# A change to a kernel

A Trainium2 kernel in Tile for eight cores. Each change is traced through the code before it is run; then its result is given, and at the end why.

## The inputs

From the reference program:

~~~python
kernel_name = 'mk_adj_preln_d2_adj_128_77babb'
~~~

The reference program's inputs, by name, type and shape, before any split over the cores:

~~~text
x: bfloat16 [8, 2048, 128]
adj: bfloat16 [2048, 2048]
L0_gnn_Theta1: bfloat16 [640, 128]
L0_gnn_bias: bfloat16 [128]
L1_gnn_w: bfloat16 [128, 128]
L1_gnn_a_src: bfloat16 [128]
L1_gnn_a_dst: bfloat16 [128]
~~~

## The kernel

This version passes the check below.

~~~python
from concourse import mybir, bass, libnrt
A = mybir.AluOpType
AF = mybir.ActivationFunctionType
BF = mybir.dt.bfloat16
F32 = mybir.dt.float32
E = mybir.EngineType
NB = 16
EPS = 1e-5
SAFE = 13.0
def input_shard_spec():
    return {"x": (("core_a", "core_b", "hbm"), None, None)}
def route(arm, dst_rank):
    lg = arm.logical - arm.logical % 8 + dst_rank
    lg %= libnrt.TRN2_NUM_CORES_PER_NODE
    pd = libnrt.logical_to_physical_core_id(lg, arm.node_id_4, trn_type="TRN2")
    ps = arm.pa.phys
    pa = libnrt.PhysicalAddress.from_phys(pd)
    assert pd // 8 == ps // 8
    return pa, libnrt.get_dma_mask_from_physical(ps, pd)
def arrivals(arm, dst_rank):
    n = 0
    base = arm.logical - arm.logical % 8
    pd = libnrt.logical_to_physical_core_id((base + dst_rank) % 128, arm.node_id_4, trn_type="TRN2")
    for r in range(1, 8):
        ps = libnrt.logical_to_physical_core_id((base + r) % 128, arm.node_id_4, trn_type="TRN2")
        n += libnrt.get_dma_mask_from_physical(ps, pd).bit_count()
    return n
def kernel(tc, ins, outs):
    nc = tc.nc
    x, adj = ins["x"], ins["adj"]
    out = outs[0]
    pid = nc.partition_id()
    def rows(ap):
        return ap.rearrange("(c p t) f -> p c t f", c=4, t=4)
    evd = nc.dram_tensor("evd", [4, 8, 128, 512], BF)
    groups = [list(range(8))]
    with tc.sbuf_pool(name="sb", bufs=1) as sb, tc.sbuf_pool(name="wk", bufs=3) as wk, \
            tc.psum_pool(name="pp", bufs=2) as pp:
        xs = sb.tile([128, NB, 128], BF, name="xs")
        adjs = sb.tile([128, NB, 2048], BF, name="adjs")
        a = [adjs[:, k, :] for k in range(NB)]
        a2 = [adjs[:, 2 * k:2 * k + 2, :].rearrange("p a b -> p (a b)") for k in range(NB // 2)]
        th = sb.tile([128, 5, 128], BF, name="th")
        wext = sb.tile([128, 129], BF, name="wext")
        bias = sb.tile([128, 128], BF, name="bias")
        nc.vector.memset(bias[:], 0.0)
        zer = sb.tile([128, 512], BF, name="zer")
        nc.vector.memset(zer[:], 0.0)
        one0 = sb.tile([128, 128], BF, name="one0")
        nc.vector.memset(one0[:], 0.0)
        nc.vector.memset(one0[0:1, :], 1.0)
        asd = sb.tile([128, 2, 128], BF, name="asd")
        for c in range(4):
            nc.sync.dma_start(out=xs[:, 4 * c:4 * c + 4, :], in_=rows(x[0])[:, c])
        av = rows(adj)
        for k in range(NB):
            nc.sync.dma_start(out=a[k], in_=av[:, k // 4, k % 4])
            if k == 6:
                nc.sync.dma_start(out=bias[0:1, :], in_=ins["L0_gnn_bias"].rearrange("(a f) -> a f", a=1))
                nc.sync.dma_start(out=th[:], in_=ins["L0_gnn_Theta1"].rearrange("(m f) o -> f m o", m=5))
        nc.sync.dma_start(out=wext[:, 0:128], in_=ins["L1_gnn_w"][:, :])
        nc.sync.dma_start(out=asd[:, 0, :], in_=ins["L1_gnn_a_src"].rearrange("(a f) -> a f", a=1).to_broadcast([128, 128]))
        nc.sync.dma_start(out=asd[:, 1, :], in_=ins["L1_gnn_a_dst"].rearrange("(a f) -> a f", a=1).to_broadcast([128, 128]))
        idn = sb.tile([128, 128], BF, name="idn")
        nc.gpsimd.memset(idn[:], 0.0)
        nc.gpsimd.affine_select(out=idn[:], in_=idn[:], pattern=[[-1, 128]], compare_op=A.not_equal,
                                fill=1.0, base=0, channel_multiplier=1)
        mone = sb.tile([128, 1], F32, name="mone")
        nc.gpsimd.memset(mone[:], -1.0)
        epst = sb.tile([128, 1], F32, name="epst")
        nc.gpsimd.memset(epst[:], EPS)
        def layernorm(src, dst, nd):
            n = src.shape[1]
            st = wk.tile([128, 4, 6], F32, name="st")
            mv = wk.tile([128, 4, 2], F32, name="mv")
            for t in range(n):
                nc.vector.bn_stats(st[:, t, :], src[:, t, :])
                nc.vector.bn_aggr(mv[:, t, :], st[:, t, :])
            rs = wk.tile([128, 4], F32, name="rs")
            nc.scalar.activation(rs[:, 0:n], mv[:, 0:n, 1], AF.Ln, bias=epst[:])
            nc.scalar.activation(rs[:, 0:n], rs[:, 0:n], AF.Exp, scale=-0.5)
            if nd < n:
                nm = wk.tile([128, 4], F32, name="nm")
                nc.vector.scalar_tensor_tensor(nm[:, nd:n], mv[:, nd:n, 0], -1.0, rs[:, nd:n], A.mult, A.mult)
            if nd:
                tmp = wk.tile([128, 4, 128], BF, name="lnt", bufs=2)
                for t in range(nd):
                    nc.vector.tensor_scalar(tmp[:, t, :], src[:, t, :], mv[:, t, 0:1], rs[:, t:t + 1], A.subtract, A.mult)
                nc.vector.tensor_scalar(dst[:, 0:nd, :], tmp[:, 0:nd, :], 0.0, None, A.max)
            for t in range(nd, n):
                nc.scalar.activation(dst[:, t, :], src[:, t, :], AF.Relu, bias=nm[:, t:t + 1], scale=rs[:, t:t + 1])
        nc.scalar.preload_act_table_set("natural_log_exp_and_others")
        h0 = [sb.tile([128, 4, 128], BF, name=f"h0_{c}") for c in range(4)]
        h0T = [sb.tile([128, 8, 128], BF, name=f"h0T_{c}") for c in range(2)]
        with tc.manual_schedule(engines={mybir.EngineType.Activation}):
            for c in range(4):
                layernorm(xs[:, 4 * c:4 * c + 4, :], h0[c][:], 4 if c == 0 else 2)
        t24 = wk.tile([128, 128], F32, name="t24", bufs=1)
        nc.vector.tensor_tensor(t24[:], th[:, 2, :], th[:, 4, :], A.add)
        thA = sb.tile([128, 128], BF, name="thA")
        nc.vector.tensor_tensor(thA[:], th[:, 0, :], t24[:], A.subtract)
        thB = sb.tile([128, 128], BF, name="thB")
        nc.vector.tensor_tensor(thB[:], th[:, 1, :], th[:, 3, :], A.add)
        thC = sb.tile([128, 128], BF, name="thC")
        nc.vector.tensor_scalar(thC[:], t24[:], 2.0, None, A.mult)
        mB = [sb.tile([128, NB, 512], BF, name=f"mB{jc}") for jc in range(4)]
        wv = [a[k].rearrange("p (c q t) -> p c t q", c=4, t=4) for k in range(NB)]
        p1T = [sb.tile([128, 512], BF, name=f"p1T{c}") for c in range(4)]
        p1v = [p1T[c][:].rearrange("p (q t) -> p t q", t=4) for c in range(4)]
        xb = sb.tile([128, NB, 128], BF, name="xb")
        with tc.psum_pool(name="p1", bufs=1) as p1:
            acc = [p1.tile([128, 512], F32, name=f"acc{q}") for q in range(4)]
            for w in range(10):
                nc.tensor.matmul(acc[w % 4][:], lhsT=zer[:, 0:128], rhs=zer[:], start=True, stop=True)
            for k in range(NB):
                for q in range(4):
                    nc.tensor.matmul(acc[q][:], lhsT=h0[k // 4][:, k % 4, :], rhs=a[k][:, 512 * q:512 * q + 512],
                                     start=(k == 0), stop=(k == NB - 1))
                if k in (9, 10):
                    h = k - 9
                    pt = pp.tile([128, 8, 128], BF, name="pt")
                    for j in range(8):
                        nc.tensor.transpose(pt[:, j, :], h0[2 * h + j // 4][:, j % 4, :], idn[:])
                    nc.scalar.copy(h0T[h][:], pt[:])
                if k in (11, 12, 13, 14):
                    c = k - 11
                    px = pp.tile([128, 4, 128], F32, name="px", tag="pz")
                    for t in range(4):
                        nc.tensor.matmul(px[:, t, :], lhsT=h0T[c // 2][:, 4 * (c % 2) + t, :], rhs=thA[:], start=(t == 0), stop=False,
                                         skip_group_check=True)
                        nc.tensor.matmul(px[:, t, :], lhsT=one0[:], rhs=bias[:], start=False, stop=True, skip_group_check=True)
                    nc.scalar.copy(xb[:, 4 * c:4 * c + 4, :], px[:])
            ms = tc.manual_schedule(engines={E.PE, E.DVE, E.Activation, E.Pool})
            ms.__enter__()
            evac = [nc.vector.tensor_copy, nc.scalar.copy]
            Z = h0
            pz = [None] * 4
            def zB(c):
                pz[c] = pp.tile([128, 4, 128], F32, name="pz") if c < 2 else p1.tile([128, 4, 128], F32, name=f"pz{c}", tag=f"acc{c - 2}")
                for t in range(4):
                    nc.tensor.matmul(pz[c][:, t, :], lhsT=h0T[c // 2][:, 4 * (c % 2) + t, :], rhs=thB[:], start=(t == 0), stop=False,
                                     skip_group_check=True)
            def zC(c):
                for t in range(4):
                    nc.tensor.matmul(pz[c][:, t, :], lhsT=p1v[c][:, t, :], rhs=thC[:], start=False, stop=True,
                                     skip_group_check=True)
                evac[c != 2](Z[c][:], pz[c][:])
            cc_cm = tc.collective(replica_groups=groups, shared_outs=[m[:] for m in mB] + [evd[:, :, :, :]], sems=9)
            cc = cc_cm.__enter__()
            mo = [sb.tile([128, 8, 128], BF, name=f"mo{jc}") for jc in range(4)]
            own = [adjs[:, bass.ds(2 * pid + b, 1), :].rearrange("p a (c q t) -> p c t (a q)", c=4, t=4) for b in range(2)]
            def bcast(jc):
                pt = pp.tile([128, 8, 128], BF, name="pt")
                for j in range(8):
                    nc.tensor.transpose(pt[:, j, :], own[j // 4][:, jc, j % 4, :], idn[:])
                nc.vector.tensor_scalar(mo[jc][:], pt[:], 0.0, None, A.is_gt)
                cc.remote_dma_broadcast_einops(mB[jc][:].rearrange("p (r b) f -> p r (b f)", b=2), mo[jc][:].rearrange("p a b -> p (a b)"),
                                               remote_sem=cc.sems[jc], repeat="R p f -> S p R f")
            zB(0)
            zB(1)
            for q in range(4):
                evac[q % 2](p1T[q][:], acc[q][:])
            bcast(0)
            bcast(1)
            zC(0)
            zC(1)
            zB(2)
            zB(3)
            zC(2)
            zC(3)
        wa = sb.tile([128, 2], F32, name="wa")
        for q in range(2):
            tmp = wk.tile([128, 128], F32, name="wtmp", bufs=1)
            nc.vector.tensor_tensor(tmp[:], wext[:, 0:128], asd[:, q, :], A.mult)
            nc.vector.reduce_sum(wa[:, q:q + 1], tmp[:], axis=mybir.AxisListType.X)
        wsb = sb.tile([128, 128], BF, name="wsb")
        nc.vector.memset(wsb[:], 1.0)
        wsq = sb.tile([128, 4], BF, name="wsq")
        nc.vector.tensor_tensor(wsq[:, 0:2], wa[:], wa[:], A.mult)
        safe = sb.tile([128, 1], F32, name="safe")
        unsafe = sb.tile([128, 1], mybir.dt.int32, name="unsafe")
        flag = []
        def guard():
            pf = pp.tile([128, 2], F32, name="pf", tag="pt")
            nc.tensor.matmul(pf[:], lhsT=wsb[:], rhs=wsq[:, 0:2], start=True, stop=True)
            nc.vector.reduce_sum(safe[:], pf[:], axis=mybir.AxisListType.X)
            nc.vector.tensor_scalar(safe[:], safe[:], SAFE, None, A.is_le)
            nc.vector.tensor_scalar(unsafe[:], safe[:], -1.0, 1.0, A.mult, A.add)
            nc.vector.tensor_scalar(wa[:], wa[:], safe[:], None, A.mult)
            nc.vector.tensor_scalar(wext[:, 0:128], wext[:, 0:128], safe[:], None, A.mult)
            nc.vector.tensor_copy(wext[:, 128:129], wa[:, 1:2])
            nc.vector.tensor_scalar(wsb[:], wsb[:], wa[:, 0:1], None, A.mult)
            flag.append(nc.values_load(unsafe[0:1, 0:1], min_val=0, max_val=1))
        x1all = sb.tile([128, NB, 128], F32, name="x1")
        x1 = [x1all[:, 4 * c:4 * c + 4, :] for c in range(4)]
        hh = [sb.tile([128, 4, 129], BF, name=f"hh{c}") for c in range(4)]
        dq = [sb.tile([128, 4], F32, name=f"dq{c}") for c in range(4)]
        dv = [sb.tile([128, 4], F32, name=f"dv{c}") for c in range(4)]
        r = sb.tile([128, 4, 512], BF, name="r")
        h2T = [p1T[c][:].rearrange("p (a b) -> p a b", a=4) for c in range(4)]
        pzs, lns, sd = {}, {}, {}
        def hop2(g, lo, hi):
            c, h = g // 2, g % 2
            if lo == 0:
                pzs[g] = pp.tile([128, 2, 128], F32, name="pz")
            for m in range(lo, hi):
                t, k = 2 * h + m // 17, m % 17
                o = pzs[g][:, m // 17, :]
                if k < NB:
                    nc.tensor.matmul(o, lhsT=wv[k][:, c, t, :], rhs=Z[k // 4][:, k % 4, :], start=(k == 0), stop=False)
                else:
                    nc.tensor.matmul(o, lhsT=idn[:], rhs=xb[:, 4 * c + t, :], start=False, stop=True)
        def xv(g):
            return x1[g // 2][:, 2 * (g % 2):2 * (g % 2) + 2, :]
        def post1(g):
            nc.vector.scalar_tensor_tensor(xv(g), pzs[g][:], 0.0, xs[:, 2 * g:2 * g + 2, :], A.max, A.add)
            st = wk.tile([128, 4, 6], F32, name="st")
            mv = wk.tile([128, 4, 2], F32, name="mv")
            for t in range(2):
                nc.vector.bn_stats(st[:, t, :], xv(g)[:, t, :])
            for t in range(2):
                nc.vector.bn_aggr(mv[:, t, :], st[:, t, :])
            rs = wk.tile([128, 4], F32, name="rs")
            lns[g] = mv, rs
        def post1b(g):
            mv, rs = lns[g]
            nc.scalar.activation(rs[:, 0:2], mv[:, 0:2, 1], AF.Ln, bias=epst[:])
            nc.scalar.activation(rs[:, 0:2], rs[:, 0:2], AF.Exp, scale=-0.5)
        def post2(g):
            mv, rs = lns[g]
            nm = wk.tile([128, 4], F32, name="nm")
            nc.vector.scalar_tensor_tensor(nm[:, 0:2], mv[:, 0:2, 0], -1.0, rs[:, 0:2], A.mult, A.mult)
            h2 = wk.tile([128, 2, 128], BF, name="h2", bufs=3)
            for t in range(2):
                nc.scalar.activation(h2[:, t, :], xv(g)[:, t, :], AF.Relu, bias=nm[:, t:t + 1], scale=rs[:, t:t + 1])
            lns[g] = h2
        def post3(g):
            c, h = g // 2, g % 2
            pt = pp.tile([128, 2, 128], BF, name="pt")
            for t in range(2):
                nc.tensor.transpose(pt[:, t, :], lns[g][:, t, :], idn[:])
            nc.scalar.copy(h2T[c][:, 2 * h:2 * h + 2, :], pt[:])
        def post4(g):
            c, h = g // 2, g % 2
            b = slice(2 * h, 2 * h + 2)
            ps = pp.tile([128, 258], F32, name="ps", tag="pt")
            for t in range(2):
                nc.tensor.matmul(ps[:, 256 + t:257 + t], lhsT=h2T[c][:, 2 * h + t, :], rhs=wext[:, 128:129], start=True, stop=True)
            nc.tensor.matmul(ps[:, 0:256], lhsT=wsb[:], rhs=h2T[c][:, b, :].rearrange("p a b -> p (a b)"), start=True, stop=True)
            ph = pp.tile([128, 2, 128], F32, name="ph", tag="pt")
            for t in range(2):
                nc.tensor.matmul(ph[:, t, :], lhsT=h2T[c][:, 2 * h + t, :], rhs=wext[:, 0:128], start=True, stop=True)
            nc.scalar.activation(dq[c][:, b], ps[:, 256:258], AF.Exp, scale=0.8)
            nc.scalar.activation(r[:, c, 256 * h:256 * h + 256], ps[:, 0:256], AF.Exp, scale=0.8)
            nc.scalar.activation(dv[c][:, b], ps[:, 256:258], AF.Exp, scale=0.2)
            sd[g] = ph
        def post5(g, act=False):
            c, h = g // 2, g % 2
            for t in range(2):
                o, v = hh[c][:, 2 * h + t, 0:128], dv[c][:, 2 * h + t:2 * h + t + 1]
                if act or t == 1:
                    nc.scalar.activation(o, sd[g][:, t, :], AF.Copy, scale=v)
                else:
                    nc.vector.tensor_scalar(o, sd[g][:, t, :], v, None, A.mult)
            nc.scalar.copy(hh[c][:, 2 * h:2 * h + 2, 128], dv[c][:, 2 * h:2 * h + 2])
        spare = []
        def ts(jc, ics, b0=0, b1=4, h=None):
            ni = len(ics)
            if h is None:
                if spare:
                    tt = spare.pop()
                elif ni == 2:
                    tt = wk.tile([128, 4096], BF, name="tw", bufs=1)[:]
                else:
                    tt = wk.tile([128, 2048], BF, name="tt", bufs=3)[:]
                tt = tt[:, 0:2048 * ni].rearrange("p (i j b) -> p i j b", i=4 * ni, j=4)
                h = {"tt": tt}
                for n, ic in enumerate(ics):
                    h[ic] = mB[jc][:, 4 * ic:4 * ic + 4, :].rearrange("p i (j b) -> p i j b", j=4), tt[:, 4 * n:4 * n + 4]
            rr = r[:, ics[0]:ics[-1] + 1, :].rearrange("p a (i b) -> p (a i) b", b=128)
            for t in range(b0, b1):
                nc.vector.tensor_scalar(h["tt"][:, :, t, :], rr, dq[jc][:, t:t + 1], 1.0, A.mult, A.max)
            return h
        zed = {}
        def zs(jc, ics, b0=0, b1=4, h=None):
            h = ts(jc, ics, 0, 0) if h is None else h
            for t in range(b0, b1):
                nc.scalar.activation(h["tt"][:, :, t, :], r[:, ics[0]:ics[-1] + 1, :].rearrange("p a (i b) -> p (a i) b", b=128),
                                     AF.Relu, scale=dq[jc][:, t:t + 1], bias=mone[:])
            for ic in ics:
                zed[jc, ic] = h[ic][1]
            return h
        def tm(h, ic, eng=None, b=slice(0, 4), z=False, i=slice(0, 4)):
            m, w = h[ic][0][:, i, b], h[ic][1][:, i, b]
            (eng or nc.vector).tensor_tensor(w if z else m, m, w, A.mult)
        def P(jc, jb, ic, ib):
            return mB[jc][:, 4 * ic + ib, 128 * jb:128 * jb + 128]
        pg = {}
        done = {}
        def gat(ic, jcs, p2, half=(0, 1)):
            if ic not in pg:
                pool, tag = [(p2, "pg0"), (p2, "pg1"), (pp, "pz"), (pp, "pt")][ic]
                pg[ic] = [pool.tile([128, 2, 129], F32, name=f"pg{ic}_{h}", tag=tag) for h in range(2)]
                done[ic] = [0, 0]
            for jc in jcs:
                jc, z = jc if isinstance(jc, tuple) else (jc, False)
                for h in half:
                    done[ic][h] += 1
                for jb in range(4):
                    for t in range(4):
                        if t // 2 in half:
                            n = done[ic][t // 2]
                            nc.tensor.matmul(pg[ic][t // 2][:, t % 2, :], lhsT=zed[jc, ic][:, t, jb, :] if z else P(jc, jb, ic, t),
                                             rhs=hh[jc][:, jb, :], start=(n == 1 and jb == 0 and t % 2 == 0),
                                             stop=(n == (4 if ic < 2 else 6) and jb == 3), skip_group_check=True)
        res = {}
        tmps = {}
        def fin1(ic):
            tmps[ic] = wk.tile([128, 4, 128], F32, name="fint", bufs=1)
            rc = wk.tile([128, 4], F32, name="rc")
            for h in range(2):
                nc.vector.reciprocal(rc[:, 2 * h:2 * h + 2], pg[ic][h][:, :, 128])
                for t in range(2):
                    b = 2 * h + t
                    nc.scalar.activation(tmps[ic][:, b, :], pg[ic][h][:, t, 0:128], AF.Copy, scale=rc[:, b:b + 1])
        def slow():
            wide = a2
            d, e = [wide[k].bitcast(F32) for k in range(2)]
            ng, ar = wide[2][:, 0:2048], wide[2][:, 2048:4096]
            hs = wide[3][:, 0:2048].rearrange("p (k f) -> p k f", f=128)
            pe = wide[3][:, 2048:4096]
            pT = wide[4][:, 0:2048].rearrange("p (k f) -> p k f", f=128)
            w0, wr, ones = [wide[4][:, 2048 + 128 * n:2176 + 128 * n] for n in range(3)]
            aa = wide[4][:, 2432:2688].rearrange("p (q f) -> p q f", q=2)
            ws = wide[4][:, 2688:2689]
            v2 = wide[4][:, 2816:4096].bitcast(F32)
            tmp, wv2, sc, mx = v2[:, 0:128], v2[:, 128:130], v2[:, 130:130 + NB], v2[:, 150:152]
            nc.sync.dma_start(out=w0, in_=ins["L1_gnn_w"][:, :])
            for q, n in enumerate(["L1_gnn_a_src", "L1_gnn_a_dst"]):
                nc.sync.dma_start(out=aa[:, q, :], in_=ins[n].rearrange("(a f) -> a f", a=1).to_broadcast([128, 128]))
                nc.vector.tensor_tensor(tmp, w0, aa[:, q, :], A.mult)
                nc.vector.reduce_sum(wv2[:, q:q + 1], tmp, axis=mybir.AxisListType.X)
            nc.vector.tensor_copy(ws, wv2[:, 0:1])
            nc.vector.memset(ones, 1.0)
            nc.vector.tensor_scalar(wr, ones, wv2[:, 1:2], None, A.mult)
            for c in range(4):
                p = pp.tile([128, 4, 128], F32, name="pd", tag="pt")
                nc.tensor.matmul(p[:].rearrange("p a b -> p (a b)"), lhsT=wr, rhs=h2T[c][:, :, :].rearrange("p a b -> p (a b)"), start=True, stop=True)
                nc.vector.tensor_copy(d.rearrange("p (c q t) -> p c t q", c=4, t=4)[:, c], p[:])
                p = pp.tile([128, 4, 128], F32, name="pd", tag="pt")
                for t in range(4):
                    nc.tensor.matmul(p[:, t, :], lhsT=h2T[c][:, t, :], rhs=w0, start=True, stop=True)
                nc.vector.tensor_copy(hs[:, 4 * c:4 * c + 4, :], p[:])
            pv = pe.rearrange("p (c q t) -> p c t q", c=4, t=4)
            p = pp.tile([128, NB], F32, name="pc", tag="pt")
            for k in range(NB):
                nc.tensor.matmul(p[:, k:k + 1], lhsT=h2T[k // 4][:, k % 4, :], rhs=ws, start=(k == 0), stop=True, skip_group_check=True)
            nc.vector.tensor_copy(sc[:, 0:NB], p[:])
            with tc.For_i(0, NB) as k:
                nc.sync.dma_start(out=ar, in_=adj.rearrange("(s t) w -> s t w", t=4)[bass.ds((k // 4) * 128, 128), bass.ds(k % 4, 1), :]
                                  .rearrange("s a w -> s (a w)"))
                nc.vector.tensor_scalar(e, d, sc[:, bass.ds(k, 1)], None, A.add)
                nc.vector.scalar_tensor_tensor(e, e, 0.2, e, A.mult, A.max)
                nc.vector.tensor_scalar(ng, ar, 0.0, -1e38, A.is_le, A.mult)
                nc.vector.tensor_tensor(e, e, ng, A.add)
                nc.vector.reduce_max(mx[:, 0:1], e, axis=mybir.AxisListType.X)
                nc.vector.tensor_scalar(mx[:, 0:1], mx[:, 0:1], -1.0, None, A.mult)
                nc.scalar.activation(pe, e, AF.Exp, bias=mx[:, 0:1])
                nc.vector.reduce_sum(mx[:, 1:2], pe, axis=mybir.AxisListType.X)
                nc.vector.reciprocal(mx[:, 1:2], mx[:, 1:2])
                for b in range(2):
                    p = pp.tile([128, 8, 128], BF, name="pq", tag="pt")
                    for j in range(8):
                        nc.tensor.transpose(p[:, j, :], pv[:, 2 * b + j // 4, j % 4, :], idn[:])
                    nc.vector.tensor_copy(pT[:, 8 * b:8 * b + 8, :], p[:])
                p = pp.tile([128, 128], F32, name="po", tag="pt")
                for j in range(NB):
                    nc.tensor.matmul(p[:], lhsT=pT[:, j, :], rhs=hs[:, j, :], start=(j == 0), stop=(j == NB - 1))
                xk = x1all[:, bass.ds(k, 1), :].rearrange("p a f -> p (a f)")
                nc.vector.scalar_tensor_tensor(xk, p[:], mx[:, 1:2], xk, A.mult, A.add)
        def fin2(ic, eng=None):
            res[ic] = wk.tile([128, 4, 128], BF, name="res", bufs=4)
            (eng or nc.vector).tensor_tensor(res[ic][:], tmps[ic][:], x1[ic][:], A.add)
        def fin(ic, h):
            if ic not in res:
                res[ic] = wk.tile([128, 4, 128], BF, name="res", bufs=4)
            rc = wk.tile([128, 4], F32, name="rc")
            nc.vector.reciprocal(rc[:, 0:2], pg[ic][h][:, :, 128])
            for t in range(2):
                b = 2 * h + t
                nc.vector.scalar_tensor_tensor(res[ic][:, b, :], pg[ic][h][:, t, 0:128], rc[:, t:t + 1],
                                               x1[ic][:, b, :], A.mult, A.add)
        ov = out[:, :, :].rearrange("r (c p t) f -> c r p (t f)", c=4, t=4)
        def send(ic, lo=0, hi=4, sem=None):
            sem = cc.sems[4 + ic if sem is None else sem]
            lo, hi = 128 * lo, 128 * hi
            src = res[ic][:].rearrange("p a b -> p (a b)")[:, lo:hi]
            for arm in tc.SwitchCoreId([E.Pool], n=256):
                if arm.logical % 8:
                    pa, mask_ = route(arm, 0)
                    cc.remote_dma(evd[ic, arm.logical % 8, :, lo:hi], src, remote_sem=sem, pid=pa.pnc, routing_id=pa.rid,
                                  dma_engine_mask=mask_)
                else:
                    cc.wait_inc(sem, arrivals(arm, 0), acquire=[evd[ic, 1:8, :, lo:hi]])
            nc.sync.dma_start(out=ov[ic][0][:, lo:hi], in_=src, cond=pid == 0)
            nc.sync.dma_start(out=ov[ic][1:8, :, lo:hi], in_=evd[ic, 1:8, :, lo:hi], cond=pid == 0)
        with tc.psum_pool(name="p2", bufs=2) as p2:
            PL = nc.gpsimd
            hop2(0, 0, 8)
            bcast(2)
            hop2(0, 8, 17)
            bcast(3)
            hop2(0, 17, 30)
            guard()
            hop2(0, 30, 34)
            H = {}
            def tsq(key, jc, ics, j0, j1):
                for t in range(j0, j1):
                    def f(t=t):
                        H[key] = ts(jc, ics, t, t + 1, H.get(key))
                    yield f
            def arrive(jc):
                return 0, 0, lambda: cc.wait_inc(cc.sems[jc], 16, acquire=[mB[jc][:]])
            queue = [(.26, 1, f) for f in tsq("00", 0, [0], 0, 4)]
            queue += [arrive(0), (0, 1, lambda: tm(H["00"], 0, PL))]
            queue += [(.26, 2, f) for f in tsq("10", 1, [0], 0, 2)]
            queue += [arrive(1), (0, 2, lambda: tm(H["10"], 0, PL, slice(0, 2)))]
            queue += [(.26, 3, f) for f in tsq("10", 1, [0], 2, 4)]
            queue += [(0, 3, lambda: tm(H["10"], 0, PL, slice(2, 4)))]
            queue += [(.26, 3, f) for f in tsq("01", 0, [1], 0, 4)]
            queue += [(0, 3, lambda: tm(H["01"], 1, PL))]
            queue += [(.26, 3, f) for f in tsq("11", 1, [1], 0, 4)]
            queue += [(.57, 3, lambda b=b: tm(H["11"], 1, b=slice(b, b + 2))) for b in (0, 2)]
            queue += [(.4, 4, f) for f in tsq("2", 2, [0, 1], 0, 2)]
            queue += [(.4, 5, f) for f in tsq("2", 2, [0, 1], 2, 4)]
            queue += [arrive(2), (0, 5, lambda: tm(H["2"], 1, PL))]
            queue += [(.57, 5, lambda b=b: tm(H["2"], 0, b=slice(b, b + 2))) for b in (0, 2)]
            def work(budget, half):
                while queue and queue[0][1] <= half and budget >= queue[0][0] - .05:
                    c, _, f = queue.pop(0)
                    f()
                    budget -= c
            for g in range(7):
                post1(g)
                if g > 0:
                    work(.6, g - 2)
                    hop2(g + 1, 0, 10)
                    post3(g - 1)
                    post1b(g)
                    hop2(g + 1, 10, 20)
                    post4(g - 1)
                    post2(g)
                    work(.35, g - 2)
                    post5(g - 1)
                    hop2(g + 1, 20, 34)
                    if g < 6:
                        work(.6, g - 1)
                else:
                    post1b(g)
                    post2(g)
                    hop2(g + 1, 0, 34)
            post1(7)
            spare.extend(a2)
            gat(0, [0], p2)
            post3(6)
            post1b(7)
            post4(6)
            post2(7)
            gat(2, [0], p2)
            post3(7)
            work(9, 5)
            post4(7)
            gat(1, [0], p2)
            cc.wait_inc(cc.sems[3], 16, acquire=[mB[3][:]])
            post5(6, True)
            post5(7, True)
            gat(0, [1], p2)
            gat(2, [2], p2)
            gat(0, [2], p2)
            T3 = ts(3, [0, 1])
            T0 = zs(0, [2, 3])
            tm(T3, 0)
            gat(0, [3], p2)
            tm(T3, 1)
            with tc.If(flag[0], preferred_fallthrough_block=True):
                slow()
            gat(1, [1], p2)
            T1 = ts(1, [2, 3])
            fin1(0)
            tm(T0, 2, PL, slice(0, 2), z=True)
            gat(1, [2, 3], p2)
            fin2(0)
            send(0)
            T2 = zs(2, [2, 3], 0, 2)
            tm(T0, 2, PL, slice(2, 4), z=True)
            tm(T1, 2)
            fin1(1)
            zs(2, [2, 3], 2, 4, T2)
            gat(3, [0, 2], p2)
            T4 = ts(3, [2, 3])
            fin2(1)
            send(1)
            tm(T0, 3, PL, slice(0, 2), z=True)
            tm(T0, 3, PL, slice(2, 4), z=True)
            gat(2, [1, (0, True)], p2)
            tm(T4, 2)
            gat(2, [3], p2)
            tm(T2, 2, z=True)
            gat(2, [(2, True)], p2)
            tm(T1, 3)
            fin1(2)
            gat(3, [1, (0, True)], p2)
            fin2(2, PL)
            send(2)
            tm(T4, 3)
            gat(3, [3], p2)
            tm(T2, 3, i=slice(0, 2), z=True)
            gat(3, [(2, True)], p2, (0,))
            tm(T2, 3, i=slice(2, 4), z=True)
            gat(3, [(2, True)], p2, (1,))
            fin(3, 0)
            send(3, 0, 2)
            fin(3, 1)
            send(3, 2, 4, 8)
        ms.__exit__(None, None, None)
        cc_cm.__exit__(None, None, None)
~~~

## The check

Each version is built for the chip and then run in the instruction-level simulator with its race detector on. The run must end, and the outputs must be finite and agree with the reference within bounds. A version can fail by a data race, a semaphore race, a deadlock, NaN or inf, wrong values, a read of memory that it has not written, or a refusal by the build. The simulator fills memory that was never written with NaN and refuses most reads of bytes that still belong to an earlier tile. Tile gives a tile its slot at its first write; tiles of one tag take their slots in the order in which the code first writes them, while other ready work may be reordered; a deadlock over slots is found when the kernel is built.

## Change 1, to the kernel above

~~~diff
--- before.py
+++ after.py
@@ -145,16 +145,17 @@
                     nc.tensor.matmul(pz[c][:, t, :], lhsT=p1v[c][:, t, :], rhs=thC[:], start=False, stop=True,
                                      skip_group_check=True)
                 evac[c != 2](Z[c][:], pz[c][:])
-            cc_cm = tc.collective(replica_groups=groups, shared_outs=[m[:] for m in mB] + [evd[:, :, :, :]], sems=9)
+            moa = sb.tile([128, 4, 8, 128], BF, name="mo")
+            mo = [moa[:, jc] for jc in range(4)]
+            cc_cm = tc.collective(replica_groups=groups, shared_outs=[m[:] for m in mB] + [evd[:, :, :, :], moa[:]], sems=9)
             cc = cc_cm.__enter__()
-            mo = [sb.tile([128, 8, 128], BF, name=f"mo{jc}") for jc in range(4)]
             own = [adjs[:, bass.ds(2 * pid + b, 1), :].rearrange("p a (c q t) -> p c t (a q)", c=4, t=4) for b in range(2)]
             def bcast(jc):
                 pt = pp.tile([128, 8, 128], BF, name="pt")
                 for j in range(8):
                     nc.tensor.transpose(pt[:, j, :], own[j // 4][:, jc, j % 4, :], idn[:])
-                nc.vector.tensor_scalar(mo[jc][:], pt[:], 0.0, None, A.is_gt)
-                cc.remote_dma_broadcast_einops(mB[jc][:].rearrange("p (r b) f -> p r (b f)", b=2), mo[jc][:].rearrange("p a b -> p (a b)"),
+                nc.vector.tensor_scalar(mo[jc], pt[:], 0.0, None, A.is_gt)
+                cc.remote_dma_broadcast_einops(mB[jc][:].rearrange("p (r b) f -> p r (b f)", b=2), mo[jc].rearrange("p a b -> p (a b)"),
                                                remote_sem=cc.sems[jc], repeat="R p f -> S p R f")
             zB(0)
             zB(1)
@@ -393,17 +394,19 @@
         ov = out[:, :, :].rearrange("r (c p t) f -> c r p (t f)", c=4, t=4)
         def send(ic, lo=0, hi=4, sem=None):
             sem = cc.sems[4 + ic if sem is None else sem]
+            ev = moa[:].rearrange("p a b f -> p (a b f)").rearrange("p (r f) -> r p f", r=8) if ic == 0 else evd[ic]
             lo, hi = 128 * lo, 128 * hi
             src = res[ic][:].rearrange("p a b -> p (a b)")[:, lo:hi]
             for arm in tc.SwitchCoreId([E.Pool], n=256):
                 if arm.logical % 8:
                     pa, mask_ = route(arm, 0)
-                    cc.remote_dma(evd[ic, arm.logical % 8, :, lo:hi], src, remote_sem=sem, pid=pa.pnc, routing_id=pa.rid,
+                    cc.remote_dma(ev[arm.logical % 8, :, lo:hi], src, remote_sem=sem, pid=pa.pnc, routing_id=pa.rid,
                                   dma_engine_mask=mask_)
                 else:
-                    cc.wait_inc(sem, arrivals(arm, 0), acquire=[evd[ic, 1:8, :, lo:hi]])
+                    cc.wait_inc(sem, arrivals(arm, 0), acquire=[ev[1:8, :, lo:hi] if ic else moa[:]])
             nc.sync.dma_start(out=ov[ic][0][:, lo:hi], in_=src, cond=pid == 0)
-            nc.sync.dma_start(out=ov[ic][1:8, :, lo:hi], in_=evd[ic, 1:8, :, lo:hi], cond=pid == 0)
+            o, e = (ov[ic][1:8, :, lo:hi], ev[1:8, :, lo:hi])
+            nc.sync.dma_start(out=o if ic else o.rearrange("r p f -> p r f"), in_=e if ic else e.rearrange("r p f -> p r f"), cond=pid == 0)
         with tc.psum_pool(name="p2", bufs=2) as p2:
             PL = nc.gpsimd
             hop2(0, 0, 8)
~~~

### Trace

1. The hunks, in order.
 - Hunk 1a: four `mo{jc}` tiles become one `moa` [128, 4, 8, 128] BF, with `mo[jc] = moa[:, jc]`. It is allocated before the collective opens.
 - Hunk 1b: `moa[:]` joins `shared_outs`. `sems=9` is unchanged.
 - Hunk 1c: `bcast` uses `mo[jc]` without `[:]`, as DVE output and as broadcast source.
 - Hunk 2a: in `send`, `ev` is a view of `moa` for ic 0 and `evd[ic]` otherwise.
 - Hunk 2b: the remote DMA of cores 1..7 targets `ev[...]`. Core 0 acquires `moa[:]` for ic 0.
 - Hunk 2c: the store to `out` for ic 0 reads `moa` through a "p r f" view.

2. Space and shape of `moa`. Four tiles of 8·128·2 = 2048 bytes per partition become one of 8192 bytes, so the total does not grow. `moa[:, jc]` is [128, 8, 128], the shape `pt` has, and its rearrange to "p (a b)" gives [128, 1024] as before. `mo[jc]` is already a view, so dropping `[:]` changes nothing. The DVE still reads one PSUM operand and writes bf16 to SBUF. This closes.

3. The landing view. `moa[:]` flattens to [128, 4096], and with r = 8 each block has 512 elements. Block r is columns 512r to 512r + 512.
 - r = 0, 1 lie in `mo[0]` (columns 0..1023).
 - r = 2, 3 lie in `mo[1]`, r = 4, 5 in `mo[2]`, and r = 6, 7 in `mo[3]`.
 - `send(0)` runs with lo = 0 and hi = 4, so 0:512. `ev[1]` is [128, 512] with partitions first, and `src` is [128, 512].
 The last core, r = 7, writes 3584..4095, which is inside the tile. Bounds close.

4. The store. Does it step partitions in a later dimension? `e` as "r p f" would have r first; the Trainium skill's DMA page warns that an SBUF side takes its partition from dim 0 only. The diff rearranges it to "p r f" for ic 0, which puts the 128 partitions first, then seven blocks, then 512 elements. `o` gets the same order in DRAM. Shapes match at [128, 7, 512]. For ic 1..3 the branch keeps `evd`. This closes on `e if ic else e.rearrange("r p f -> p r f")`.

5. Arrival counts. `sem = cc.sems[4]` for ic 0, with `arrivals(arm, 0)` summing mask bits over r = 1..7. Senders use the same `route` masks, so the count does not depend on whether the destination is SBUF or DRAM. No other use of `sems[4]` exists: bcast uses 0..3, `send(1..3)` uses 5..7, and the last half uses 8. Values close.

6. Unwritten data. Core 0's store reads blocks 1..7, each written by one remote core and waited for by `cc.wait_inc(sem, arrivals(arm, 0), acquire=[... moa[:]])`. Block 0 still holds mask data and is not read by the store, since `src` supplies row 0. On other cores `cond=pid == 0` skips the store. This closes.

7. Who else touches core 0's `moa`? On core 0, `nc.vector.tensor_scalar(mo[jc], pt[:], ...)` writes it, and `cc.remote_dma_broadcast_einops(... mo[jc] ..., remote_sem=cc.sems[jc], ...)` reads it to send masks to every core. In the old code nothing wrote `mo` after that, so nobody had to know when the read ended. Now cores 1..7 write it. What orders those writes after core 0's read?

8. The DVE writes first. Core 1's `send(0)` follows `gat(0, [3], p2)`, whose masks come after `cc.wait_inc(cc.sems[3], 16, acquire=[mB[3][:]])` on core 1, with waits on `sems[0]`, `[1]` and `[2]` earlier through `arrive`. Sixteen increments over eight source cores means all eight, core 0 included, have delivered to core 1. So core 0's DVE writes of all four `mo` precede core 1's send. Write against write closes.

9. The broadcast reads. Take core 1 writing block 1, columns 512..1023 of core 0, which is the second half of `mo[0]`. Core 1's `sems[0]` at 16 tells it that core 0's `mo[0]` reached core 1. It says nothing of the copies to cores 2..7, which increment `sems[0]` on those cores. Do those copies share an order with the one to core 1? Two increments per source and eight destinations point to different engines for different destinations. The Trainium skill's DMA page states that nothing orders DMAs across the 16 engines, and that a later descriptor's completion proves earlier reads done only within one queue of one engine.

10. Is there an indirect order, with another core vouching for its copy? Core 1 waits for core 5's broadcasts. Core 5 issues `bcast(0)` and `bcast(1)` right after the collective opens, and `bcast(2)` and `bcast(3)` amid `hop2(0, ...)`, before any `arrive`. Core 5's broadcasts therefore do not follow its receipt of core 0's masks, and nothing in core 5's signals proves that core 0's read for core 5 ended. The sharpest pair is core 6 or 7 writing into `mo[3]`: core 0's `bcast(3)` copy to core 5 may be outstanding when core 6 has its own copy.

11. Does core 0 grant the space? Its only statement about `moa` after the broadcasts, apart from its own store, is the acquire in `send(0)`. That wait runs on core 0 and may wait for its local readers, but it signals nothing to the senders, and the remote branch holds no wait of its own. The entry of the collective with `shared_outs` comes before the broadcasts, so it cannot cover them. The suspicion stays open: remote write against local DMA read, on core 0's SBUF. Time between `bcast(3)` and `send(0)` is long, so values would usually be right, yet no semaphore gives the order. How the broadcast helper attributes its read to its eight increments is not printed; one joint completion would close the pair.

12. The remaining places. Send 1..3 still use `evd` with disjoint blocks and keep their waits. The store of ic 0 is the last reader of `moa`, and no later write exists. These close.

13. Weighing. Shapes, counts and the SBUF view are sound. The one fault is the reuse of `moa` as landing space while a writing core knows only its own copy of core 0's broadcast to be done. The forecast is a data race between core r's `cc.remote_dma(ev[...])` and core 0's broadcast read of `mo[jc]`; the remaining doubt is a detector that completes the broadcast as one unit.

Verdict before the run: it fails with a data race (chance of passing: 33 in 100).

### Result

The version failed with a data race.

~~~text
concourse.bass_interp.WorkerRaceCondition: Worker process crashed during simulation: 1 (exit code 1)
Worker 1 raised bass_rust.RaceCondition: Multi-core race on mo_408: prior op issued by core 0, current op issued by core 4 (detected on core 0)
WRITE(mo_408) without proper synchronization with prior op READ(mo_408) that updates DMAHOSTGEN3_88 to 16, but this WRITE only waited on DMAHOSTGEN3_88 >= 0. The prior op reads the source of core 0's remote-DMA group 3: 8 of 8 directions arrived; core 0 semaphore 103: arrival value 12, this WRITE is ordered after 0; core 5 semaphore 103: arrival value 12, this WRITE is ordered after 0; core 1 semaphore 103: arrival value 12, this WRITE is ordered after 0; core 4 semaphore 103: arrival value 12, this WRITE is ordered after 16; core 2 semaphore 103: arrival value 12, this WRITE is ordered after  [cut]
Prior Instruction I-528 :  PL RemoteDMABroadcastHostgenTriggerAnt wait:S[DVE_88]>=69 out=[dt.bfloat16@mB2_258_set:[[8192, 128], [1, 8192]]] in=[dt.bfloat16@mo_408_set+2048:[[4096, 128], [1, 1024]]] contiguous_bytes=2048 remote_sem=103 remote_sem_name=collective_2_88 local_sem_update=SyncUpdate(sync_type='semaphore', id=125, ant_name='DMAHOSTGEN3_88', update_mode='sem-add-imm', update_value=16, update_reg=None) src_stride_d=0 src_stride_i=262144 src_stride_j=0 dst_stride_s=2048 dst_stride_i=262144 dst_stride_j=0 dim_i=128 dim_j=1 dst_shared=False cce=0 cce_dtype=0 replica_group_size=8 port_peer [cut]
[cut]
~~~

## Trying a fix

Steps 7, 9 and 10 found this race. The message gives core 4's write to `mo_408` against core 0's read at +2048, `mo[2]`, where block 4 starts. Core 4 is ordered after 16 on its own semaphore 103, but after 0 on those of cores 0, 1 and 5.

~~~diff
--- before.py
+++ after.py
@@ -96,5 +96,5 @@
             for c in range(4):
                 layernorm(xs[:, 4 * c:4 * c + 4, :], h0[c][:], 4 if c == 0 else 2)
-        t24 = wk.tile([128, 128], F32, name="t24", bufs=1)
+        t24 = wk.tile([128, 128], F32, name="t24", tag="wtmp", bufs=1)
         nc.vector.tensor_tensor(t24[:], th[:, 2, :], th[:, 4, :], A.add)
         thA = sb.tile([128, 128], BF, name="thA")
@@ -148,5 +148,7 @@
             moa = sb.tile([128, 4, 8, 128], BF, name="mo")
             mo = [moa[:, jc] for jc in range(4)]
-            cc_cm = tc.collective(replica_groups=groups, shared_outs=[m[:] for m in mB] + [evd[:, :, :, :], moa[:]], sems=9)
+            ack = sb.tile([128, 16], BF, name="ack")
+            acks = sb.tile([128, 8, 16], BF, name="acks")
+            cc_cm = tc.collective(replica_groups=groups, shared_outs=[m[:] for m in mB] + [evd[:, :, :, :], moa[:], acks[:]], sems=10)
             cc = cc_cm.__enter__()
             own = [adjs[:, bass.ds(2 * pid + b, 1), :].rearrange("p a (c q t) -> p c t (a q)", c=4, t=4) for b in range(2)]
@@ -476,4 +478,7 @@
             gat(1, [0], p2)
             cc.wait_inc(cc.sems[3], 16, acquire=[mB[3][:]])
+            for jc in range(4):
+                PL.tensor_copy(ack[:, 4 * jc:4 * jc + 4], mB[jc][:, 0, 0:4])
+            cc.remote_dma_broadcast_einops(acks[:], ack[:], remote_sem=cc.sems[9], repeat="R p f -> S p R f")
             post5(6, True)
             post5(7, True)
@@ -494,4 +499,5 @@
             gat(1, [2, 3], p2)
             fin2(0)
+            cc.wait_inc(cc.sems[9], 16, acquire=[acks[:]], block_collective=True)
             send(0)
             T2 = zs(2, [2, 3], 0, 2)
~~~

Each core's `ack` is written after its reads of all four `mB`, so 16 on `cc.sems[9]` shows that every copy of every `mo[jc]` has arrived, and the Pool wait holds `send(0)` behind that. All acknowledgements precede the wait, so no cycle forms. The two tiles take 288 bytes per partition, and sharing the `wtmp` slot frees 512. The doubts are whether the broadcast accepts 32-byte rows and whether the blocking wait behaves after the `tc.If`. Chance of passing: 74 in 100.

The patched version passed the check.

The run confirms that the acknowledgement round passes the check with the landing space still in `moa`; the patched version was not run on a chip. The patch cures the fault, with more order than the writes need: all eight cores acknowledge all four masks, and each core's later sends wait on Pool. The `wtmp` sharing was not tested alone, so its need is unproven.

## Why change 1 failed

A pushed broadcast adds its increments on each receiver, so a receiver's count vouches for its own copy only. A write into the source must be ordered after the read for every copy. The message judges this by the arrival on each receiver, and it also names core 0's own count `DMAHOSTGEN3_88`, for which the write waited only at 0. Before change 1 the peers' rows landed in `evd` in DRAM, and nothing remote wrote `mo`.

On a chip, not run, neither the code nor the message shows a copy still outstanding at that write.

The trace in hindsight. Steps 7 to 11 decided it, step 9 most. Step 10's "sharpest pair", cores 6 and 7 on `mo[3]`, was an example; the message names another pair under the same rule.

Step 11 has two false phrases. "That wait runs on core 0" is wrong: by default `cc.wait_inc` executes nothing and orders core 0's later accesses. "Its eight increments" is wrong: 2 to each of eight receivers makes 16.

Step 9's "different engines for different destinations" was a guess. The doubt over one joint completion is settled: the message names one, `DMAHOSTGEN3_88` at 16, for which the write waited only at 0, and beside it the arrival of each direction on its receiver's semaphore. The patched version passed, so the check found no second fault behind the race.

To carry over. When a pushed broadcast's source is reused as a landing buffer for peers' remote writes, check that each writer is ordered after every receiver's copy, not only its own.
